# A change to a kernel

A Trainium2 kernel in raw Bass. Each change is traced through the code before it is run; then its result is given, and at the end why.

## The inputs

From the reference program:

~~~python
kernel_name = 'mk_xattn_ffn_d2_seqx_r4_8fef6e'
~~~

The reference program's inputs, by name, type and shape:

~~~text
x: float32 [2, 1024, 256]
ctx_1024: float32 [2, 77, 256]
L0_xattn_Wq: float32 [256, 256]
L0_xattn_bq: float32 [256]
L0_xattn_Wk: float32 [256, 256]
L0_xattn_bk: float32 [256]
L0_xattn_Wv: float32 [256, 256]
L0_xattn_bv: float32 [256]
L0_ffn_w_gate: float32 [1024, 256]
L0_ffn_w_up: float32 [1024, 256]
L0_ffn_w_down: float32 [256, 1024]
L1_xattn_Wq: float32 [256, 256]
L1_xattn_bq: float32 [256]
L1_xattn_Wk: float32 [256, 256]
L1_xattn_bk: float32 [256]
L1_xattn_Wv: float32 [256, 256]
L1_xattn_bv: float32 [256]
L1_xattn_Wo: float32 [256, 256]
L1_xattn_bo: float32 [256]
L1_ffn_Wqkv: float32 [6, 256, 3072]
L1_ffn_q_scale: float32 [6, 64]
L1_ffn_k_scale: float32 [6, 64]
L1_ffn_Wo: float32 [6, 1024, 256]
L1_ffn_ln_g: float32 [6, 256]
L1_ffn_ln_b: float32 [6, 256]
L1_ffn_W1: float32 [6, 256, 1364]
L1_ffn_b1: float32 [6, 1364]
L1_ffn_W2: float32 [6, 682, 256]
L1_ffn_b2: float32 [6, 256]
~~~

## The kernel

This version passes the check below. Parts that the changes do not touch are left out, as marked.

~~~python
from contextlib import ExitStack
import numpy as np
import concourse.bass as bass
from concourse import mybir
F32 = mybir.dt.float32
F32R = mybir.dt.float32r
BF16 = mybir.dt.bfloat16
I32 = mybir.dt.int32
ALU = mybir.AluOpType
ACT = mybir.ActivationFunctionType
AXIS_X = mybir.AxisListType.X
P = 128
SEQS = 2
TOKENS = 1024
TILES = TOKENS // P
DIM = 256
# ... lines 17 to 19 left out
HEADS = 16
# ... lines 21 to 25 left out
HD = 64
ROT = HD // 2
INNER = HEADS * HD
WINDOW = 64
# ... lines 30 to 33 left out
FF = DIM * 4 * 2 // 3
FCH = 6
# ... lines 36 to 42 left out
W1_COLS = KC * 2 * FF
# ... lines 44 to 62 left out
def start_counts(engine, *per_tile, counts=1):
    for semaphore in flat(per_tile):
        engine.sem_inc(semaphore, counts)
class Early:
    def __init__(self, nc, ctx, counters):
        def sb(name, shape, dt=F32):
            return ctx.enter_context(nc.sbuf_tensor(name, shape, dt))
# ... lines 70 to 77 left out
    def cross_tensors(self, nc, ctx, n):
        def sb(name, shape, dt=F32):
            return ctx.enter_context(nc.sbuf_tensor(f"cross{n}_{name}", shape, dt))
# ... lines 81 to 84 left out
        self.seq, tile = index % SEQS, index // SEQS
        self.t = first_tile + tile
        self.before, self.this = before[tile:tile + 2] if before else (self.t + 1, self.t + 2)
        self.last_seq, self.last = 1 - self.seq, (self.this if self.seq else self.before)
# ... lines 89 to 100 left out
        before = [engine.snap(n + 1 + tile) for tile in range(tiles + 1)]
# ... lines 102 to 112 left out
def inverse_std(pool, moments, epsilon, half_power, rstd, moments_ready, normed, rstd_step, before, this):
    pool.wait_ge(moments_ready, this)
    pool.wait_ge(normed, before)
    pool.tensor_tensor(rstd, moments[:, 1:2], epsilon, ALU.add).then_inc(rstd_step, 1)
    pool.wait_ge(rstd_step, before * 2 + 1)
    pool.tensor_tensor(rstd, rstd, half_power, ALU.pow).then_inc(rstd_step, 1)
def cross_attention(nc, stream, ident, early, tensors, score_scale, project, name, wqkv_raw=None, kept=None):
    ctx, counters = ExitStack(), Counters(nc)
    def sb(what, shape, dt=F32):
        return ctx.enter_context(nc.sbuf_tensor(f"{name}_{what}", shape, dt))
    def sem(what):
        return counters.new(f"{name}_{what}")
    def sems(what):
        return [sem(f"{what}{s}") for s in range(SEQS)]
    with counters, ctx:
# ... lines 128 to 147 left out
        qT = [sb(f"qT{s}", [P, KC, P]) for s in range(SEQS)]
# ... lines 149 to 155 left out
        pairs = [ctx.enter_context(nc.psum_tensor(f"{name}_pair{g}", [P, 2, 512], F32)) for g in range(3)]
# ... lines 157 to 160 left out
        loaded, consts_made = early.cross_loaded[1 if project else 0], sem("consts_made")
# ... lines 162 to 168 left out
        qT_ready, qT_copied = sems("qT_ready"), sems("qT_copied")
        scores_ready = [sems("scores_a_ready"), sems("scores_b_ready")]
        top_ready = [sems("top_a_ready"), sems("top_b_ready")]
        lowered = [sems("scores_a_lowered"), sems("scores_b_lowered")]
        probs_ready = [sems("probs_a_ready"), sems("probs_b_ready")]
        probsT_ready = [sems("probsT_a_ready"), sems("probsT_b_ready")]
        probsT_copied = [sems("probsT_a_copied"), sems("probsT_b_copied")]
        o_ready, den_summed, den_inverted, o_normed = \
            [sems(n) for n in ("o_ready", "den_summed", "den_inverted", "o_normed")]
        oT_ready, oT_copied, y_ready = sems("oT_ready"), sems("oT_copied"), sems("y_ready")
# ... lines 179 to 182 left out
        def _(pool):
            start_counts(pool, rstd_step, counts=2)
            pool.memset(half_power[:], -0.5).then_inc(consts_made, 1)
            pool.memset(epsilon[:], 1e-5).then_inc(consts_made, 1)
            pool.wait_ge(consts_made, 3)
# ... lines 188 to 200 left out
            def add_bias(item):
                seq, tile = item.seq, stream_tile(stream, item)
                pool.wait_ge(xn_ready[seq], item.this)
                pool.tensor_tensor(tile, tile, bo, ALU.add).then_inc(biased[seq], 1)
# ... lines 205 to 212 left out
        def _(dve):
            start_counts(dve, last_moments_ready, last_normed)
            start_counts(dve, moments_ready, xn_ready, top_ready, lowered, den_summed, den_inverted, o_normed, added)
            dve.tensor_copy(ident16[:], ident[:]).then_inc(consts_made, 1)
            dve.wait_ge(loaded, LOADS * DMA)
            for seq in range(SEQS):
                dve.wait_ge(kv_ready, seq + 1)
                dve.tensor_tensor(vals[seq][:].rearrange("k h d -> k (h d)"), pairs[seq][0:CTX, 0, 0:DIM],
                                  cx[:, SEQS], ALU.add).then_inc(vals_made, 1)
# ... lines 222 to 236 left out
            def lower_scores(half, item):
                seq, cols = item.seq, slice(half * HALF, (half + 1) * HALF)
                scores = pairs[1 + half][:, :, 0:HALF // 2 * CTX].rearrange("p b (h k) -> p b h k", k=CTX)
                dve.wait_ge(scores_ready[half][seq], item.this)
                dve.tensor_reduce(top[seq][:, cols], scores, AXIS_X, ALU.max).then_inc(top_ready[half][seq], 1)
# ... lines 242 to 247 left out
            def denominators(item):
                seq = item.seq
                for half in range(2):
                    dve.wait_ge(probs_ready[half][seq], item.this)
# ... lines 252 to 270 left out
            def add_output(item):
                if project:
# ... lines 273 to 276 left out
                    dve.tensor_tensor(tile, tile, y_bank, ALU.add).then_inc(added[item.seq], 1)
# ... lines 278 to 297 left out
        def _(act):
# ... lines 299 to 304 left out
            if project:
                act.wait_ge(early.wqkv_loaded, 3 * DMA)
                for n in range(3):
                    cols = slice(n * QKV_COLS // 3, (n + 1) * QKV_COLS // 3)
                    act.activation(early.wqkv_hi[:, cols], wqkv_raw[:, n], ACT.Copy).then_inc(wqkv_hi_done, 1)
# ... lines 310 to 315 left out
            def copy_qT(item):
                seq = item.seq
                act.wait_ge(qT_ready[seq], item.this)
                act.wait_ge(scores_ready[1][seq], item.before)
                for c in range(KC):
                    last = act.activation(qT[seq][:, c, :], q_bank[:, c * P:(c + 1) * P], ACT.Identity, bias=bq[:, c:c + 1])
                last.then_inc(qT_copied[seq], 1)
            def exponentials(half, item):
                seq = item.seq
                act.wait_ge(lowered[half][seq], item.this)
                act.activation(probs[seq][:, half], probs[seq][:, half], ACT.Exp, scale=score_scale)\
                    .then_inc(probs_ready[half][seq], 1)
            def copy_probsT(half, item):
# ... lines 329 to 331 left out
                act.activation(probsT[half][seq][:].rearrange("k h n -> k (h n)"),
                               pairs[0][0:CTX, :, :].rearrange("p b n -> p (b n)"), ACT.Copy)\
                    .then_inc(probsT_copied[half][seq], 1)
            def copy_oT(item):
                if project:
                    act.wait_ge(oT_ready[item.seq], item.this)
                    act.wait_ge(y_ready[item.seq], item.before)
                    act.activation(oT[item.seq][:].rearrange("p c n -> p (c n)"), oT_bank, ACT.Copy)\
                        .then_inc(oT_copied[item.seq], 1)
# ... lines 341 to 355 left out
        def _(pe):
            mm, tr = pe.matmul, pe.transpose
            start_counts(pe, xnT_ready, qT_ready, scores_ready, probsT_ready, o_ready, oT_ready, y_ready)
            pe.wait_ge(loaded, LOADS * DMA)
            pe.wait_ge(consts_made, 3)
# ... lines 361 to 376 left out
            def turn_xn(item):
                pe.wait_ge(xn_ready[item.seq], item.this)
                pe.wait_ge(qT_copied[item.last_seq], item.last)
# ... lines 380 to 389 left out
            def scores(half, item):
                seq = item.seq
                pe.wait_ge(qT_copied[seq], item.this)
# ... lines 393 to 401 left out
                last.then_inc(scores_ready[half][seq], 1)
            def turn_probs(half, item):
                seq = item.seq
                pe.wait_ge(probs_ready[half][seq], item.this)
                if half == 0:
                    pe.wait_ge(probsT_copied[1][item.last_seq], item.last)
                else:
                    pe.wait_ge(probsT_copied[0][seq], item.this)
# ... lines 410 to 412 left out
            def values(item):
                seq = item.seq
                pe.wait_ge(probsT_copied[0][seq], item.this)
                pe.wait_ge(probsT_copied[1][seq], item.this)
# ... lines 417 to 428 left out
            def output(item):
                if project:
                    pe.wait_ge(oT_copied[item.seq], item.this)
# ... lines 432 to 437 left out
def bit_feed_forward(nc, stream, ident, raw, loaded, attn_w, wqkv_loaded):
    ctx, counters = ExitStack(), Counters(nc)
    def sb(what, shape, dt=F32):
        return ctx.enter_context(nc.sbuf_tensor(f"bit_{what}", shape, dt))
    def sem(what):
        return counters.new(f"bit_{what}")
    def sems(what):
        return [sem(f"{what}{s}") for s in range(SEQS)]
    def psum(what, shape, dt=F32):
        return ctx.enter_context(nc.psum_tensor(f"bit_{what}", shape, dt))
    MATRIX = KC * BIT_INNER
    IC = BIT_INNER // P
    with counters, ctx:
# ... lines 451 to 478 left out
        consts_made, setup = sem("consts_made"), sem("setup")
# ... lines 480 to 494 left out
        def _(pool):
            start_counts(pool, rstd_step, counts=2)
            pool.memset(half_power[:], -0.5).then_inc(consts_made, 1)
            pool.memset(epsilon[:], 1e-5).then_inc(consts_made, 1)
            pool.memset(ones[:], 1.0).then_inc(consts_made, 1)
            pool.memset(minus_round[:], -ROUND).then_inc(consts_made, 1)
            pool.wait_ge(consts_made, 5)
# ... lines 502 to 507 left out
        def _(dve):
# ... lines 509 to 511 left out
            dve.tensor_copy(ident16[:], ident[:]).then_inc(consts_made, 1)
# ... lines 513 to 548 left out
            def quantise_x(item):
# ... lines 550 to 558 left out
                dve.tensor_scalar(xq[seq][:], xn[seq][:], -ROUND, None, ALU.add).then_inc(xq_ready[seq], 1)
# ... lines 560 to 578 left out
        def _(act):
# ... lines 580 to 605 left out
            act.wait_ge(consts_made, 5)
            pipeline(act, (1, silu_of_gate), (2, copy_xqT), (0, finish_hq), (0, copy_hqT))
        @block.tensor
        def _(pe):
            mm, tr = pe.matmul, pe.transpose
            start_counts(pe, xqT_ready, gate_ready, up_ready, hqT_ready, down_ready)
            pe.wait_ge(consts_made, 5)
            pe.wait_ge(setup, 1)
            mm(low_banks[0][:, 0:3], ones[:], sums[:], start=True, stop=True).then_inc(total_ready, 1)
# ... lines 615 to 621 left out
            def gate_and_up(item):
                pe.wait_ge(xqT_copied[item.seq], item.this)
                for w, out, ready, freed in ((wg, gate_sum, gate_ready, silu_done), (wu, up_sum, up_ready, h_ready)):
                    pe.wait_ge(freed[item.last_seq], item.last)
                    for n in range(2):
                        for c in range(KC):
                            last = mm(out[:, n, :], xqT[item.seq][:, c, :], w[:, c, n * 512:(n + 1) * 512],
# ... lines 629 to 636 left out
            def down(item):
                pe.wait_ge(hqT_copied[item.seq], item.this)
                for c in range(IC):
                    last = mm(down_sum[item.seq], hqT[item.seq][:, c, :], wd[:, c, :], start=(c == 0), stop=(c == IC - 1))
                last.then_inc(down_ready[item.seq], 1)
            pipeline(pe, (1, gate_and_up), (-1, down), (2, turn_xq), (0, turn_hq))
def local_layers(nc, stream, ident, early, attn_w, ffn_w, rope_tables, depth):
    ctx, counters = ExitStack(), Counters(nc)
    def sb(name, shape, dt=F32):
        return ctx.enter_context(nc.sbuf_tensor(name, shape, dt))
    def sem(name):
        return counters.new(name)
    def sems(name):
        return [sem(f"{name}{s}") for s in range(SEQS)]
    with counters, ctx:
# ... lines 652 to 654 left out
        head_scales = aw[:, WO_COLS:].rearrange("p (k o d) -> p k o d", o=1, d=HD)
# ... lines 656 to 659 left out
        w2 = fw[:, W1_COLS:W1_COLS + W2_COLS].rearrange("p (f n) -> p f n", n=DIM)
        norm_gb = fw[:, W1_COLS + W2_COLS:W1_COLS + W2_COLS + NORM_COLS]
        b1 = fw[:, W1_COLS + W2_COLS + NORM_COLS:FFN_COLS]
# ... lines 663 to 666 left out
        three = sb("three", [P, HEADS])
        newton = sb("newton", [P, HEADS])
        smallest = sb("smallest", [P, HEADS])
        one = sb("one", [P, 1])
# ... lines 671 to 685 stand in the diff
        V = [[sb(f"V{s}{b}", [P, HEADS, HD + 1]) for b in range(2)] for s in range(SEQS)]
# ... lines 687 to 693 stand in the diff
        probs = sb("probs", [P, 2, HALF, P])
        probsT_halves = sb("probsT", [P, 2, HALF, P])
        probsT = [probsT_halves[:, h] for h in range(2)]
        oT_hi, oT_lo = [sb(f"oT_{part}", [P, INNER // P, P], F32R) for part in ("hi", "lo")]
        stage = probs[:, 0].rearrange("p i n -> p (i n)")[:, 0:SPLIT]
        stats = [sb(f"stats{s}", [P, 6]) for s in range(SEQS)]
        moments = [sb(f"moments{s}", [P, 2]) for s in range(SEQS)]
        rstd = [sb(f"rstd{s}", [P, 1]) for s in range(SEQS)]
# ... lines 702 to 709 stand in the diff
        small = [ctx.enter_context(nc.psum_tensor(f"small{s}", [P, 512], F32)) for s in range(SEQS)]
        v_bank, x_bank, y_bank = small[0][:], small[1][:, 0:DIM], small[1][:, DIM:2 * DIM]
        z_bank = [small[0][:, s * DIM:(s + 1) * DIM] for s in range(SEQS)]
        first_xn_bank, xn_bank = pairs[0][:, 0, :], small[1][:]
        attn_w_loaded, tables_loaded = early.attn_rest_loaded, early.tables_loaded
        ffn_w_loaded = sem("ffn_w_loaded")
        consts_made = sem("consts_made")
# ... lines 717 to 719 left out
        xT_copied = sems("xT_copied")
        xT_split = sems("xT_split")
        stage_loaded = sem("stage_loaded")
        w_hi_done = sem("w_hi_done")
# ... lines 724 to 726 left out
        squared = [sems("q_squared"), sems("k_squared")]
        summed = [sems("q_summed"), sems("k_summed")]
        cos_done = [sems("q_cos_done"), sems("k_cos_done")]
        floored_sums = [sems("q_floored_sums"), sems("k_floored_sums")]
        logged = [sems("q_sums_logged"), sems("k_sums_logged")]
        seeded = [sems("q_norms_seeded"), sems("k_norms_seeded")]
        norm_step = [sems("q_norm_step"), sems("k_norm_step")]
        rotated = [sems("q_rotated"), sems("k_rotated")]
        normed = [sems("q_normed"), sems("k_normed")]
        v_copied = sems("v_copied")
        v_mixed = sems("v_mixed")
        qT_ready = sems("qT_ready")
# ... lines 739 to 744 stand in the diff
        probs_ready = [sems("probs_a_ready"), sems("probs_b_ready")]
        probsT_ready = [sems("probsT_a_ready"), sems("probsT_b_ready")]
        probsT_copied = [sems("probsT_a_copied"), sems("probsT_b_copied")]
        o_ready = [sems("o_a_ready"), sems("o_b_ready")]
# ... lines 749 to 751 left out
        oT_copied = sems("oT_copied")
# ... lines 753 to 765 left out
        xnT_copied = sem("xnT_copied")
        xnT_split = sem("xnT_split")
        hidden_ready = [sem(f"hidden_ready{g}") for g in range(3)]
        gelu_done = [sem(f"gelu_done{g}") for g in range(3)]
# ... lines 770 to 776 stand in the diff
                self.seq, self.t, self.before, self.this, self.b = seq, t, before, this, b
        def items(engine, layer_tiles, two, tiles):
            first = engine.snap(layer_tiles + two * 2)
            count = [first] + [engine.snap(first + n) for n in range(1, tiles + 1)]
# ... lines 781 to 803 left out
        def scores_view(g):
            return pairs[g][:, :, :].rearrange("p b (i k) -> p b i k", k=P)
        block = ctx.enter_context(nc.Block())
        @block.sync
        def _(sp):
# ... lines 809 to 815 left out
            with sp.Fori(0, depth) as layer:
                layer_tiles = sp.snap(layer * TILES + 1)
                with sp.Fori(0, TILES // 2) as two:
                    first = sp.snap(layer_tiles + two * 2)
# ... lines 820 to 839 left out
                first = sp.snap(layer_tiles + 1)
                for seq in range(SEQS):
                    sp.wait_ge(attn_added[seq], first)
                    load_shifted(seq, 0, 1)
                with sp.Fori(0, TILES - 1) as t:
                    before = sp.snap(first + t)
# ... lines 846 to 860 left out
        def _(pool):
# ... lines 862 to 865 left out
            pool.memset(half_power[:], -0.5).then_inc(consts_made, 1)
            pool.memset(epsilon[:], 1e-5).then_inc(consts_made, 1)
            pool.memset(three[:], 3.0).then_inc(consts_made, 1)
            pool.memset(smallest[:], 1e-24).then_inc(consts_made, 1)
            pool.memset(one[:], 1.0).then_inc(consts_made, 1)
            for seq in range(SEQS):
# ... lines 872 to 878 stand in the diff
                s, y, z = sums[seq][:, cols], inverse[seq][:, cols], newton[:]
                pool.tensor_tensor(z, y, y, ALU.mult).then_inc(norm_step[i][seq], 1)
                pool.wait_ge(norm_step[i][seq], norms_before + 1)
                pool.tensor_tensor(z, z, s, ALU.mult).then_inc(norm_step[i][seq], 1)
# ... lines 883 to 886 left out
            def add_rotated(i, seq, this):
                pool.wait_ge(cos_done[i][seq], this)
                pool.tensor_tensor(rot[i][:], rot[i][:], sin_part[i][:], ALU.add).then_inc(rotated[i][seq], 1)
            def scale_by_norms(i, seq, this, norms):
                inv = inverse[seq][:, i * HEADS:(i + 1) * HEADS].rearrange("p (h o) -> p h o", o=1)
                pool.wait_ge(norm_step[i][seq], norms)
                pool.wait_ge(rotated[i][seq], this)
                pool.tensor_tensor(rot[i][:], rot[i][:], inv.to_broadcast([P, HEADS, HD]), ALU.mult)\
                    .then_inc(normed[i][seq], 1)
            def scale_tables():
                for i in range(4):
                    pool.tensor_tensor(layer_tables[:, i], layer_tables[:, i],
                                       head_scales[:, i].to_broadcast([P, TILES, HD]), ALU.mult)\
                        .then_inc(tables_scaled, 1)
            def weights_lo(cols, source, done):
                pool.wait_ge(w_hi_done, done)
# ... lines 903 to 907 left out
            with pool.Fori(0, depth) as layer:
                layer_tiles = pool.snap(layer * TILES + 1)
                with pool.Fori(0, TILES) as t:
# ... lines 911 to 914 left out
                    for seq in range(SEQS):
                        add_rotated(0, seq, this)
                        pool.wait_ge(seeded[0][seq], this)
                        refine_norms(0, seq, norms_before)
                        scale_by_norms(0, seq, this, norms)
                        pool.wait_ge(seeded[1][seq], this)
# ... lines 921 to 927 left out
                def start(before, this):
                    inverse_stds(before, this)
                    pool.wait_ge(w1_hi_done, layer + 1)
                    pool.tensor_tensor(w1_lo_cols[:, :], fw[:, 0:W1_COLS], w1_hi_cols[:, :].bitcast(F32), ALU.subtract)\
# ... lines 932 to 934 left out
                    pool.tensor_tensor(hidden[:, FCH - 1, :], ones, ones, ALU.mult).then_inc(ones_made, 1)
# ... lines 936 to 945 left out
        def _(dve):
            start_counts(dve, xT_split, summed, cos_done, top_ready, lowered, oT_split, den_inverted,
                         o_normed, attn_added, moments_ready, xn_ready, xnT_split, floored_sums)
            start_counts(dve, gated, counts=2)
            dve.tensor_copy(ident16[:], ident[:]).then_inc(consts_made, 1)
            dve.wait_ge(consts_made, CONSTS)
            for seq in range(SEQS):
                dve.sem_inc(stream_final[seq], TILES + 1)
            def times_sin(i, item, last, pair=pairs[0]):
                product = pair[:, :, :].rearrange("p b (h d) -> p (b h) d", d=HD)
                sin = layer_tables[:, 2 * i + 1, bass.ds(item.t, 1), :]
                dve.wait_ge(squared[i][item.seq], item.this)
                if last:
                    dve.wait_ge(rotated[i][last.seq], last.this)
                dve.tensor_tensor(sin_part[i][:, :, 0:ROT], product[:, :, ROT:HD],
                                  sin[:, :, 0:ROT].to_broadcast([P, HEADS, ROT]), ALU.mult)
                dve.tensor_tensor(sin_part[i][:, :, ROT:HD], product[:, :, 0:ROT],
                                  sin[:, :, ROT:HD].to_broadcast([P, HEADS, ROT]), ALU.mult)
            def times_cos(i, item, last, pair=pairs[0]):
                product = pair[:, :, :].rearrange("p b (h d) -> p (b h) d", d=HD)
# ... lines 966 to 968 left out
                dve.tensor_tensor(rot[i][:], product, cos.to_broadcast([P, HEADS, HD]), ALU.mult)\
                    .then_inc(cos_done[i][item.seq], 1)
            def sum_squares(i, item):
                seq, cols = item.seq, slice(i * HEADS, (i + 1) * HEADS)
# ... lines 973 to 979 stand in the diff
            def lower_scores(item, half, last):
                seq = item.seq
                cols = slice(half * HALF, (half + 1) * HALF)
                scores = pairs[1 + half][:, :, :].rearrange("p b (i k) -> p (b i) k", k=P)
                dve.wait_ge(scores_ready[half][seq], item.this)
                dve.tensor_reduce(top[:, cols], scores, AXIS_X, ALU.max).then_inc(top_ready[half][seq], 1)
# ... lines 986 to 989 left out
            def values_out(item, last):
                seq = item.seq
                most = pairs[1][:, :, 0:SLOTS * (HD + 1)].rearrange("p b (h d) -> p b h d", d=HD + 1)
                rest = pairs[2][:, 0, 0:(HEADS - 2 * SLOTS) * (HD + 1)].rearrange("p (h d) -> p h d", d=HD + 1)
                dve.wait_ge(o_ready[0][seq], item.this)
                dve.wait_ge(o_ready[1][seq], item.this)
                dve.reciprocal(rden[:, 0:2 * SLOTS].rearrange("p (b h o) -> p b h o", b=2, o=1), most[:, :, :, HD:HD + 1])
                dve.reciprocal(rden[:, 2 * SLOTS:HEADS].rearrange("p (h o) -> p h o", o=1), rest[:, :, HD:HD + 1])\
# ... lines 998 to 1000 left out
                dve.tensor_tensor(values_sum[:, 0:2 * SLOTS].rearrange("p (b h) d -> p b h d", b=2), most[:, :, :, 0:HD],
                                  rden[:, 0:2 * SLOTS].rearrange("p (b h o) -> p b h o", b=2, o=1)
                                  .to_broadcast([P, 2, SLOTS, HD]), ALU.mult)
                dve.tensor_tensor(values_sum[:, 2 * SLOTS:HEADS], rest[:, :, 0:HD],
                                  rden[:, 2 * SLOTS:HEADS].rearrange("p (h o) -> p h o", o=1)
                                  .to_broadcast([P, HEADS - 2 * SLOTS, HD]), ALU.mult).then_inc(o_normed[seq], 1)
            def split_xT(item):
                seq = item.seq
                dve.wait_ge(xT_copied[seq], item.this)
# ... lines 1010 to 1013 left out
            def split_oT(item):
                dve.wait_ge(oT_copied[item.seq], item.this)
                dve.tensor_tensor(oT_lo[:].rearrange("p c n -> p (c n)"),
                                  pairs[1][:, :, :].rearrange("p b n -> p (b n)"),
# ... lines 1018 to 1025 left out
            with dve.Fori(0, depth) as layer:
# ... lines 1027 to 1087 left out
                def step(t, before, this, following):
# ... lines 1089 to 1092 left out
                    for f in range(FCH):
# ... lines 1094 to 1098 left out
                        if f == FCH - 1:
                            dve.wait_ge(ones_made, layer + 1)
                        dve.scalar_tensor_tensor(hidden[0:n, f, :], pairs[g][0:n, f % 2, 0:DIM],
                                                 b1[0:n, f:f + 1], gate[0:n, f, :], ALU.add, ALU.mult)\
# ... lines 1103 to 1109 left out
                    for seq in range(SEQS):
                        dve.wait_ge(xs_loaded[seq], next_loaded)
                        dve.tensor_tensor(stream[:, seq, bass.ds(t + 1, 1), :],
                                          stream[:, seq, bass.ds(t + 1, 1), :],
                                          z_bank[seq].rearrange("p (o n) -> p o n", o=1), ALU.add)\
# ... lines 1115 to 1119 left out
        def _(act):
            def copy_xT(item):
                act.wait_ge(xT_ready[item.seq], item.this)
                act.wait_ge(v_ready[item.seq], item.before * 2)
                act.activation(xT_hi[item.seq], x_bank.rearrange("p (c n) -> p c n", c=KC), ACT.Copy)\
# ... lines 1125 to 1133 stand in the diff
                seq, cols = item.seq, slice(i * HEADS, (i + 1) * HEADS)
                act.wait_ge(floored_sums[i][seq], item.this)
                act.wait_ge(normed[i][seq], item.before)
                act.activation(inverse[seq][:, cols], sums[seq][:, cols], ACT.Ln).then_inc(logged[i][seq], 1)
                act.wait_ge(logged[i][seq], item.this)
                act.activation(inverse[seq][:, cols], inverse[seq][:, cols], ACT.Exp, scale=-0.5)\
                    .then_inc(seeded[i][seq], 1)
            def copy_values(half, item):
# ... lines 1142 to 1144 left out
                act.activation(V[seq][item.b][:, half * HALF:(half + 1) * HALF, 0:HD],
                               v_bank.rearrange("p (h d) -> p h d", d=HD), ACT.Copy).then_inc(v_copied[seq], 1)
            def mix_values(item):
                seq, b = item.seq, item.b
                act.wait_ge(v_copied[seq], item.this * 2)
                act.dma_start(V[seq][1 - b][0:WINDOW], V[seq][b][0:WINDOW]).then_inc(v_mixed[seq], DMA)
            def copy_qT(item, last):
                act.wait_ge(qT_ready[item.seq], item.this)
                if last:
                    act.wait_ge(scores_ready[1][last.seq], last.this)
                act.activation(qT.rearrange("p c n -> p (c n)"),
                               pairs[0][:, :, :].rearrange("p b n -> p (b n)"), ACT.Copy)\
# ... lines 1157 to 1165 stand in the diff
            def copy_probsT(item, half, last):
                act.wait_ge(probsT_ready[half][item.seq], item.this)
                act.wait_ge(o_ready[half][1 - item.seq], last)
# ... lines 1169 to 1175 stand in the diff
                act.wait_ge(stage_loaded, loads)
                act.activation(wqkv_hi_cols[:, cols], source, ACT.Copy).then_inc(w_hi_done, 1)
            def wo_leading(layers):
                act.wait_ge(attn_w_loaded, layers * DMA)
                act.activation(wo_hi_cols[:, :], aw[:, 0:WO_COLS], ACT.Copy).then_inc(wo_hi_done, 1)
            copy_xT(AttentionItem(0, 0, 1, 2, 0))
            wo_leading(1)
            with act.Fori(0, depth) as layer:
# ... lines 1184 to 1191 left out
                def start(first, second):
                    for i in range(2):
                        square(i, first, None, pairs[i])
                        seed_norms(i, first)
                    copy_values(0, first)
                    copy_values(1, first)
                    copy_xT(second)
                    act.wait_ge(wo_lo_done, layer + 1)
                    copy_qT(first, None)
                    mix_values(first)
                def step(previous, item, following, second):
# ... lines 1203 to 1205 left out
                        square(0, following, item)
                    copy_kT(item)
                    if following:
                        copy_values(0, following)
# ... lines 1210 to 1215 stand in the diff
                    copy_probsT(item, 0, last)
                    exponentials(item, 1)
                    copy_probsT(item, 1, last)
                    if not following:
                        act.wait_ge(ffn_w_loaded, (layer + 1) * DMA)
                        act.wait_ge(scores_ready[1][1], this)
                        act.activation(w1_hi_cols[:, :], fw[:, 0:W1_COLS], ACT.Copy).then_inc(w1_hi_done, 1)
# ... lines 1223 to 1230 left out
                    act.activation(oT_hi[:].rearrange("p c n -> p (c n)"),
                                   pairs[1][:, :, :].rearrange("p b n -> p (b n)"), ACT.Copy)\
                        .then_inc(oT_copied[seq], 1)
                    if following:
                        mix_values(following)
                def scaled_xnT(bank, before, this):
# ... lines 1237 to 1247 left out
                    act.activation(x_hi[:], xnT, ACT.Copy).then_inc(xnT_copied, 1)
                attention(act, layer_tiles, start, step)
                act.preload_act_table(ACT.Gelu)
                def start(before, this):
                    layer_end = act.snap(layer_tiles + TILES)
                    following = act.snap((layer + 1) % DEPTH)
                    for seq in range(SEQS):
                        for i in range(2):
                            act.wait_ge(summed[i][seq], layer_end)
# ... lines 1257 to 1259 left out
                def step(t, before, this, following):
                    chunks = [act.snap(before * 2 + 1), act.snap(before * 2 + 2)]
                    stage_loads = act.snap(before * DMA)
                    for f in range(FCH):
# ... lines 1264 to 1266 left out
                        act.activation(gate[0:n, f, :], pairs[g][0:n, f % 2, DIM:2 * DIM], ACT.Gelu,
                                       bias=b1[0:n, FCH + f:FCH + f + 1]).then_inc(gelu_done[g], 1)
# ... lines 1269 to 1276 left out
        def _(pe):
            mm, tr = pe.matmul, pe.transpose
            def turn_x(item, loads):
                pe.wait_ge(xs_loaded[item.seq], loads)
                for c in range(KC):
                    final = tr(x_bank[:, c * P:(c + 1) * P], xs[item.seq][:, c * P:(c + 1) * P], ident[:])
                final.then_inc(xT_ready[item.seq], 1)
            def project(out, seq, at):
                hi, lo, w_hi, w_lo = xT_hi[seq], xT_lo[seq], wqkv_hi[:, :, at:at + 512], wqkv_lo[:, :, at:at + 512]
                for c in range(KC):
                    mm(out, hi[:, c, :], w_hi[:, c, :], start=(c == 0), stop=False)
                    mm(out, hi[:, c, :], w_lo[:, c, :], start=False, stop=False)
                    final = mm(out, lo[:, c, :], w_hi[:, c, :], start=False, stop=(c == KC - 1))
                return final
            def query_or_key(i, item, pair=pairs[0]):
                for n in range(2):
                    final = project(pair[:, n, :], item.seq, i * INNER + n * 512)
                final.then_inc(qk_ready[i][item.seq], 1)
            def value_half(half, item):
                project(v_bank, item.seq, 2 * INNER + half * 512).then_inc(v_ready[item.seq], 1)
            def turn(g, rows, ready):
                for c in range(INNER // P):
                    final = tr(pairs[g][:, c // 4, (c % 4) * P:(c % 4 + 1) * P], rows[:, c * P:(c + 1) * P], ident[:])
                final.then_inc(ready, 1)
            def output(item, part, parts):
                chunks = INNER // P // parts
                for c in range(part * chunks, (part + 1) * chunks):
                    mm(y_bank, oT_hi[:, c, :], wo_hi[:, c, :], start=(c == 0), stop=False)
                    mm(y_bank, oT_hi[:, c, :], wo_lo[:, c, :], start=False, stop=False)
                    final = mm(y_bank, oT_lo[:, c, :], wo_hi[:, c, :], start=False, stop=(c == INNER // P - 1))
                if part == parts - 1:
                    final.then_inc(y_ready[item.seq], 1)
            def turn_k(item):
                pe.wait_ge(normed[1][item.seq], item.this)
                turn(2, rot[1][:].rearrange("p h d -> p (h d)"), kT_ready[item.seq])
            def turn_q(item):
# ... lines 1313 to 1319 stand in the diff
                    mm(view[:, odd], ident16[:], mask, start=True, stop=False, skip_group_check=True)
# ... lines 1321 to 1332 stand in the diff
                    (pairs[2][:, 0], head - 2 * SLOTS)
                return bank[:, at * (HD + 1):(at + 1) * (HD + 1)]
            def values(item, half):
                seq, b = item.seq, item.b
                for odd in range(2):
                    for i in range(HALF // 2):
                        at, head = odd * (HALF // 2) + i, half * HALF + 2 * i + odd
                        out = value_slot(head)
                        mm(out[0:WINDOW, :], probsT[half][:, at, 0:WINDOW], V[seq][1 - b][:, head, :],
                           start=True, stop=True)
                        final = mm(out[WINDOW:P, :], probsT[half][:, at, WINDOW:P], V[seq][b][:, head, :],
                                   start=True, stop=True)
                return final
            start_counts(pe, xT_ready, qk_ready, qT_ready, kT_ready, scores_ready, probsT_ready, o_ready,
                         oT_ready, y_ready, xnT_ready, z_ready)
            start_counts(pe, hidden_ready, v_ready, counts=2)
            pe.wait_ge(consts_made, CONSTS)
            pe.wait_ge(early.band_loaded, DMA)
            turn_x(AttentionItem(0, 0, 1, 2, 0), LOAD)
            with pe.Fori(0, depth) as layer:
                layer_tiles = pe.snap(layer * TILES + 1)
                def start(first, second):
                    loads = pe.snap((first.before + layer_tiles - 1) * LOAD)
                    pe.wait_ge(xT_split[first.seq], first.this)
                    pe.wait_ge(w_lo_done, layer_tiles + 1)
                    query_or_key(0, first)
                    query_or_key(1, first, pairs[1])
                    for seq in range(SEQS):
                        pe.wait_ge(stream_final[seq], layer_tiles + TILES)
                    value_half(0, first)
                    pe.wait_ge(v_copied[first.seq], first.before * 2 + 1)
                    value_half(1, first)
                    turn_x(second, loads)
                    turn_q(first)
                def step(previous, item, following, second):
                    seq, this = item.seq, item.this
                    last = item.before if seq == 0 else this
                    pe.wait_ge(qT_copied[seq], this)
# ... lines 1371 to 1379 left out
                    pe.wait_ge(kT_copied[seq], this)
# ... lines 1381 to 1389 left out
                    pe.wait_ge(probs_ready[0][seq], this)
# ... lines 1391 to 1395 left out
                    pe.wait_ge(probsT_copied[0][seq], this)
                    values(item, 0).then_inc(o_ready[0][seq], 1)
                    pe.wait_ge(probs_ready[1][seq], this)
# ... lines 1399 to 1401 left out
                    if previous:
                        if second:
                            pe.wait_ge(xT_split[second.seq], second.this)
# ... lines 1405 to 1408 left out
                    pe.wait_ge(probsT_copied[1][seq], this)
# ... lines 1410 to 1497 left out
def finish(nc, stream, kept, out):
    with (nc.sbuf_tensor("kept_rows", [P, SEQS, TILES, DIM], F32) as rows, Counters(nc) as counters,
# ... lines 1500 to 1502 left out
        def _(sp):
            for seq in range(SEQS):
                sp.dma_start(rows[:, seq], kept[seq].rearrange("(t p) n -> p t n", p=P)).then_inc(kept_loaded, DMA)
            for seq in range(SEQS):
                sp.wait_ge(summed_up, seq + 1)
                sp.dma_start(out[seq].rearrange("(t p) n -> p t n", p=P), rows[:, seq]).then_inc(out_stored, DMA)
# ... lines 1509 to 1515 left out
def build(nc, x, ctx_rows, xattn0, bit_w, xattn1, attn_w, ffn_w, rope, band, causal, head_rows, out):
    kept = nc.dram_tensor("kept", (SEQS, TOKENS, DIM), F32, kind="Internal").ap()
    with Counters(nc) as loads, ExitStack() as ctx:
        stream = ctx.enter_context(nc.sbuf_tensor("stream", [P, SEQS, TILES + 1, DIM], F32))
        ident = ctx.enter_context(nc.sbuf_tensor("ident", [P, P], F32))
# ... lines 1521 to 1556 left out
def lay_out(x):
    def rows(w):
# ... lines 1559 to 1622 left out
~~~

## The check

Each version is built for the chip and then run in the instruction-level simulator with its race detector on. The run must end, and the outputs must be finite and agree with the reference within bounds. A version can fail by a data race, a semaphore race, a deadlock, NaN or inf, wrong values, a read of memory that it has not written, or a refusal by the build. The simulator fills memory that was never written with NaN and refuses most reads of bytes that still belong to an earlier tile.

## Change 1, to the kernel above

~~~diff
--- before.py
+++ after.py
@@ -671,15 +671,15 @@
         xs = [sb(f"xs{s}", [P, DIM]) for s in range(SEQS)]
         x_hi, x_lo = [sb(f"x_{part}", [P, KC, SEQS, P], F32R) for part in ("hi", "lo")]
         xT_hi, xT_lo = [[part[:, :, s, :] for s in range(SEQS)] for part in (x_hi, x_lo)]
-        work = sb("work", [P, 2, HEADS, HD])
-        sq = [work[:, i] for i in range(2)]
+        work = sb("work", [P, FCH * SEQS * P])
+        sq = work[:, 0:INNER].rearrange("p (h d) -> p h d", d=HD)
         sums = [sb(f"sums{s}", [P, 2 * HEADS]) for s in range(SEQS)]
         inverse = [sb(f"inverse{s}", [P, 2 * HEADS]) for s in range(SEQS)]
         attention_only = nc.sbuf_base
         rot = [sb(f"rot{i}", [P, HEADS, HD]) for i in range(2)]
         sin_part = [sb(f"sin_part{i}", [P, HEADS, HD]) for i in range(2)]
-        kT_by_buffer = [[sb(f"kT{s}{b}", [P, HEADS // 2, P]) for s in range(SEQS)] for b in range(2)]
-        kT = [[kT_by_buffer[b][s] for b in range(2)] for s in range(SEQS)]
+        w1_rest = sb("w1_rest", [P, 2 * W1_COLS - 4 * INNER])
+        kT = [sb(f"kT{s}", [P, HEADS // 2, P + WINDOW]) for s in range(SEQS)]
         qT = aw[:, 0:INNER].rearrange("p (c n) -> p c n", n=P)
         values_sum = aw[:, INNER:2 * INNER].rearrange("p (h d) -> p h d", d=HD)
         assert 2 * INNER <= WO_COLS
@@ -687,7 +687,7 @@
         w1_hi_cols, w1_lo_cols = [nc.alloc_sbuf_tensor_at(f"w1_{part}", [P, W1_COLS], F32R,
                                                          offset=attention_only + i * W1_COLS * 4)
                                   for i, part in enumerate(("hi", "lo"))]
-        assert 2 * W1_COLS <= (len(rot) + len(sin_part) + SEQS) * INNER
+        assert 2 * W1_COLS <= (len(rot) + len(sin_part)) * INNER + w1_rest.shape[1]
         w1_hi, w1_lo = [part[:, :].rearrange("p (c n) -> p c n", c=KC) for part in (w1_hi_cols, w1_lo_cols)]
         top = sb("top", [P, HEADS])
         rden = sb("rden", [P, HEADS])
@@ -702,8 +702,7 @@
         xn = [sb(f"xn{s}", [P, DIM]) for s in range(SEQS)]
         xnT = probs[:, 1].rearrange("p i n -> p (i n)")[:, 0:KC * SEQS * P]\
             .rearrange("p (c s n) -> p c s n", c=KC, s=SEQS)
-        gate = work[:, :, :, :].rearrange("p i h d -> p (i h d)")[:, 0:FCH * SEQS * P]\
-            .rearrange("p (f n) -> p f n", f=FCH)
+        gate = work[:, :].rearrange("p (f n) -> p f n", f=FCH)
         hidden = probsT_halves[:, :, :, :].rearrange("p h i n -> p (h i n)")[:, 0:FCH * SEQS * P]\
             .rearrange("p (f n) -> p f n", f=FCH)
         pairs = [ctx.enter_context(nc.psum_tensor(f"pair{g}", [P, 2, 512], F32)) for g in range(3)]
@@ -739,6 +738,7 @@
         qT_copied = sems("qT_copied")
         kT_ready = sems("kT_ready")
         kT_copied = sems("kT_copied")
+        past_kept = sems("past_keys_kept")
         scores_ready = [sems("scores_a_ready"), sems("scores_b_ready")]
         top_ready = [sems("top_a_ready"), sems("top_b_ready")]
         lowered = [sems("scores_a_lowered"), sems("scores_b_lowered")]
@@ -770,7 +770,7 @@
         gated = [sem(f"gated{g}") for g in range(3)]
         z_ready = sems("z_ready")
         stream_final = sems("stream_final")
-        CONSTS = 6 + 6 * SEQS
+        CONSTS = 6 + 5 * SEQS
         LOAD = 3 * DMA
         class AttentionItem:
             def __init__(self, seq, t, before, this, b):
@@ -872,7 +872,7 @@
                 for b in range(2):
                     pool.memset(V[seq][b][:, :, 0:HD], 0.0).then_inc(consts_made, 1)
                     pool.memset(V[seq][b][:, :, HD:HD + 1], 1.0).then_inc(consts_made, 1)
-                    pool.memset(kT[seq][b][:], 0.0).then_inc(consts_made, 1)
+                pool.memset(kT[seq][:], 0.0).then_inc(consts_made, 1)
             pool.wait_ge(consts_made, CONSTS)
             def refine_norms(i, seq, norms_before):
                 cols = slice(i * HEADS, (i + 1) * HEADS)
@@ -973,7 +973,7 @@
                 s = sums[seq][:, cols]
                 dve.wait_ge(squared[i][seq], item.this)
                 dve.wait_ge(norm_step[i][seq], item.before * NORM_OPS)
-                dve.tensor_reduce(s, sq[i], AXIS_X, ALU.add).then_inc(summed[i][seq], 1)
+                dve.tensor_reduce(s, sq, AXIS_X, ALU.add).then_inc(summed[i][seq], 1)
                 dve.wait_ge(summed[i][seq], item.this)
                 dve.wait_ge(normed[i][seq], item.before)
                 dve.tensor_tensor(s, s, smallest[:], ALU.max).then_inc(floored_sums[i][seq], 1)
@@ -1125,9 +1125,11 @@
                     .then_inc(xT_copied[item.seq], 1)
             def square(i, item, last, pair=pairs[0]):
                 act.wait_ge(qk_ready[i][item.seq], item.this)
-                if last:
-                    act.wait_ge(summed[i][last.seq], last.this)
-                act.activation(sq[i].rearrange("p h d -> p (h d)"),
+                if i:
+                    act.wait_ge(summed[0][item.seq], item.this)
+                elif last:
+                    act.wait_ge(summed[1][last.seq], last.this)
+                act.activation(sq.rearrange("p h d -> p (h d)"),
                                pair[:, :, :].rearrange("p b n -> p (b n)"), ACT.Square)\
                     .then_inc(squared[i][item.seq], 1)
             def seed_norms(i, item):
@@ -1157,9 +1159,13 @@
                     .then_inc(qT_copied[item.seq], 1)
             def copy_kT(item):
                 act.wait_ge(kT_ready[item.seq], item.this)
-                act.wait_ge(scores_ready[1][item.seq], item.before)
-                act.activation(kT[item.seq][item.b][:].rearrange("p c n -> p (c n)"),
-                               pairs[2][:, :, :].rearrange("p b n -> p (b n)"), ACT.Copy).then_inc(kT_copied[item.seq], 1)
+                act.wait_ge(past_kept[item.seq], item.before)
+                act.activation(kT[item.seq][:, :, 0:P], pairs[2][:, :, :].rearrange("p b (c n) -> p (b c) n", n=P),
+                               ACT.Copy).then_inc(kT_copied[item.seq], 1)
+            def keep_past(item):
+                act.wait_ge(scores_ready[1][item.seq], item.this)
+                act.activation(kT[item.seq][:, :, P:P + WINDOW], kT[item.seq][:, :, WINDOW:P], ACT.Copy)\
+                    .then_inc(past_kept[item.seq], 1)
             def exponentials(item, half):
                 act.wait_ge(lowered[half][item.seq], item.this)
                 act.activation(probs[:, half], probs[:, half], ACT.Exp).then_inc(probs_ready[half][item.seq], 1)
@@ -1169,7 +1175,7 @@
                 act.activation(probsT[half].rearrange("p i n -> p (i n)"),
                                pairs[1 + half][:, :, :].rearrange("p b n -> p (b n)"), ACT.Copy)\
                     .then_inc(probsT_copied[half][item.seq], 1)
-            start_counts(act, w_hi_done, xT_copied, squared, logged, seeded, qT_copied, kT_copied, probs_ready, probsT_copied, oT_copied,
+            start_counts(act, w_hi_done, xT_copied, squared, logged, seeded, qT_copied, kT_copied, past_kept, probs_ready, probsT_copied, oT_copied,
                          xnT_scaled, xnT_copied)
             start_counts(act, gelu_done, v_copied, counts=2)
             def weights_hi(cols, source, loads):
@@ -1210,6 +1216,7 @@
                     if second:
                         copy_xT(second)
                     exponentials(item, 0)
+                    keep_past(item)
                     if following:
                         seed_norms(0, following)
                         square(1, following, item)
@@ -1313,7 +1320,7 @@
                 pe.wait_ge(normed[0][item.seq], item.this)
                 turn(0, rot[0][:].rearrange("p h d -> p (h d)"), qT_ready[item.seq])
             def scores(item, half):
-                seq, b = item.seq, item.b
+                seq = item.seq
                 view = scores_view(1 + half)
                 mask = masks[:, bass.ds(item.t, 1), :].to_broadcast([P, HALF // 2, P])
                 for odd in range(2):
@@ -1321,12 +1328,12 @@
                 for i in range(HALF // 2):
                     for odd in range(2):
                         rows, c = slice(odd * HD, (odd + 1) * HD), half * (HALF // 2) + i
-                        q, k, k_before = qT[rows, c, :], kT[seq][b][rows, c, :], kT[seq][1 - b][rows, c, :]
+                        q, k = qT[rows, c, :], kT[seq][rows, c, :]
+                        own_and_past = k.rearrange("p (s w) -> p s w", w=WINDOW)[:, 0:3:2, :]
                         first, second = view[0:WINDOW, odd, i, :], view[WINDOW:P, odd, i, :]
                         kw = dict(start=False, stop=True, skip_group_check=True)
-                        mm(first[:, 0:WINDOW], q[:, 0:WINDOW], k[:, 0:WINDOW], **kw)
-                        mm(first[:, WINDOW:P], q[:, 0:WINDOW], k_before[:, WINDOW:P], **kw)
-                        final = mm(second, q[:, WINDOW:P], k, **kw)
+                        mm(first, q[:, 0:WINDOW], own_and_past, **kw)
+                        final = mm(second, q[:, WINDOW:P], k[:, 0:P], **kw)
                 final.then_inc(scores_ready[half][seq], 1)
             def value_slot(head):
                 bank, at = (pairs[1][:, head // SLOTS], head % SLOTS) if head < 2 * SLOTS else \
~~~

### Trace

1. Hunks in order.
- `work` becomes `[P, FCH * SEQS * P]`, and `sq` becomes one view of its first INNER columns.
- `kT_by_buffer` goes. `w1_rest` is added under the w1 overlay, and `kT` becomes one `[P, 8, 192]` tensor per sequence.
- The overlay assert and `gate` are rewritten.
- Two semaphores `past_kept` are added, and CONSTS becomes 6 + 5*SEQS. There is one kT memset per sequence.
- `sum_squares` reads the shared `sq`, and `square` has new waits.
- `copy_kT` writes columns 0:128 after `past_kept`. `keep_past` is new, is started by `start_counts(act, ...)`, and is called after `exponentials(item, 0)`.
- `scores` uses one 3-D moving operand for own and past keys.

2. Overlay arithmetic. FF = 256*4*2//3 = 682. The 128-partition split of DIM gives KC = 2, so W1_COLS = 2728 and both halves take 5456 columns. `rot` and `sin_part` give 4*1024 = 4096, and `w1_rest` gives 5456 - 4096 = 1360. The assert reads 5456 <= 5456 and holds. The four 4096-byte tensors precede `w1_rest` directly after `attention_only`, so w1_lo ends at its last column. Does w1 now overwrite `kT`? No: `kT` is allocated after `w1_rest`.

3. Space. `work` falls from 2048 to 1536 columns, kT falls from 4096 to 3072, and `w1_rest` adds 1360. The net is 176 columns, or 704 bytes, less per partition. `gate` needs 6*256 = 1536 columns, exactly `work`.

4. Constants. The five printed pool memsets before the sequence loop plus `ident16` on DVE make 6. Each sequence adds four V memsets and one kT memset, 5. Total 16 = 6 + 5*2. The wait neither overshoots nor hangs.

5. The shared `sq`. Can `square(1, x)` overwrite squares of `square(0, x)` that DVE has not summed? It waits `act.wait_ge(summed[0][item.seq], item.this)`, and `summed` is raised by the reduce that reads `sq`. Can `square(0, following, item)` overwrite key squares of `item`? It waits `summed[1][last.seq], last.this`, which is that item's key reduce. For tile 0 of sequence 0 with this = 2, `summed` starts at 1 and reaches 2 after one reduce, so the value is exact.

6. Does the new wait in `square(1)` hang? In `start`, `square(0)` is followed by `seed_norms(0)`, which waits `floored_sums[0]`. DVE raises that after its own `dve.wait_ge(summed[i][seq], item.this)`. In `step`, `seed_norms(0, following)` also stands just before `square(1, following, item)`. So the new wait is already met whenever it is reached. `square(0, following, item)` waits on a key sum whose squares ACT made earlier. That wait stood in the other index's call before, and DVE reaches `sum_squares(1, item)` without needing `square(0, following)` unless its hidden order puts the next query first. `seed_norms(1, item)` also lies before this point: it is printed in `start`, while its place in `step` is left out.

7. Layer borders. `square(0, first, None)` has no wait on a previous item. The last item's key sum was awaited by `act.wait_ge(summed[i][seq], layer_end)` in the feed-forward start, before `gate` was written over `work`. Gate reads by DVE precede the hidden layer and the z output, and thus the next projection behind `qk_ready`. Formerly `sq[0]` covered the same 1024 columns and had the same order, so the first square gains no new bytes.

8. Key layout. `k` is 64 rows by 192 columns, viewed as three blocks of 64; `0:3:2` takes blocks 0 and 2. Block 0 is own keys 0:64, and block 2 is columns 128:192, filled by `keep_past` from columns 64:128 of the previous tile. The old code put own keys in output columns 0:64 and `k_before[:, WINDOW:P]` in 64:128. The same order results, so the unchanged `mask` still matches. The second half reads `k[:, 0:P]`, the whole current tile.

9. Operand legality of `mm(first, q[:, 0:WINDOW], own_and_past, **kw)`. The output has 64 partitions by 128 columns; the moving operand is 64 by 2 by 64, also 128 columns, with partitions still in dim 0 and a later step of 128 elements inside the 192-column row. The Trainium skill's SBUF page says later dims are element steps along the partition, and this one stays within the row. Output rank 2 meets moving rank 3; the counts agree, but whether the builder compares ranks is not printed. Row and column positions are unchanged, and `start=False` still adds to the bits set by the mask matmul over the same columns.

10. First trip of the key buffer. Tile 0: this = 2, before = 1. `copy_kT` waits `past_kept` >= 1, met by `start_counts`. PE waits CONSTS before any work, so the pool memset precedes `kT_ready` and this copy. Block 2 is zero from the memset, so it is finite and written. `scores` reads after `kT_copied` >= 2. `keep_past` waits `scores_ready[1]` >= 2, then raises `past_kept` to 2. Tile 1 waits `past_kept` >= 2.

11. Races on `kT`. Does `keep_past` read columns 64:128 before its own engine's copy has landed? `scores_ready[1]` comes from PE after its wait on `kT_copied`, so the copy is complete. Does it overwrite block 2 while PE still reads? Half 0 is before half 1 in PE order; the Trainium skill states that matmuls complete in program order, so the last one's increment covers all reads. Does the next copy overwrite columns 64:128 under `keep_past`? `act.wait_ge(past_kept[item.seq], item.before)` closes that. The next `scores` is ordered behind it through `kT_copied`. The wait dropped from `copy_kT`, `scores_ready[1]` before, is implied by `past_kept`.

12. Middle and last tiles. Tile 4 of layer 0 has this = 6, before = 5; five completed items leave `past_kept` at 1 + 4 = 5 before it, counting tiles 0 to 3. `keep_past(item)` is not under `if following`, so the last item also raises it. At the next layer, before = 9 and `past_kept` is 1 + 8 = 9. Block 2 then holds tile 7 of the preceding layer. The old code likewise left buffer 1 holding that tile for `k_before` at tile 0, so the masked columns receive the same finite data. Step 10's count for tile 0 holds for every layer.

13. Deadlock through `keep_past`. ACT now waits for scores half 1 before `copy_probsT(item, 0, last)`. Could PE issue half 1 only after `probsT_copied[0]`? After that wait PE's lines are `values(item, 0)` and directly the wait on `probs_ready[1]`, which itself depends on half-1 scores. So half 1 is issued before the `probsT_copied[0]` wait. Before that, PE's printed waits are `qT_copied`, `kT_copied` and `probs_ready[0]`, all produced ahead of `keep_past` on ACT (the place of this item's `copy_qT` is hidden, but qT is needed for the half-0 scores that ACT already awaited). No cycle follows from printed lines; lines 1381-1389 and 1391-1395 are left out.

14. Shape of the copies. `copy_kT` reads `pairs[2]` as (b c) n with b step 512 and c step 128, which merges to 8 by 128. The destination is 8 by 128 with row step 192. `keep_past` is 8 by 64 on both sides, without overlap. ACT may read PSUM and write SBUF.

15. Weighing. No fault is found. The riskiest new access is the write of block 2 by `keep_past`; `act.wait_ge(scores_ready[1][item.seq], item.this)` closes it before, and the `past_kept` wait closes it after. Residual doubt lies in the rank of the stepped moving operand and the unprinted step order. The forecast is a pass.

Verdict before the run: it passes the check (chance of passing: 85 in 100).

### Result

The version passed the check. It also gave the right result on a Trainium2 chip.

## Why change 1 passed

A near version read memory that it had not written, or went out of bounds:

~~~text
RuntimeError: Attempt to read data for sbuf tensor kT0 (id: 177) accessed memory that's potentially conflicting with
  - w1_lo_3112 (line 686, 
~~~

From that version to this one (the hunks that bear on the fault; 4 others are left out):

~~~diff
--- before.py
+++ after.py
@@ -679,4 +679,5 @@
         rot = [sb(f"rot{i}", [P, HEADS, HD]) for i in range(2)]
         sin_part = [sb(f"sin_part{i}", [P, HEADS, HD]) for i in range(2)]
+        w1_rest = sb("w1_rest", [P, 2 * W1_COLS - 4 * INNER])
         kT = [sb(f"kT{s}", [P, HEADS // 2, P + WINDOW]) for s in range(SEQS)]
         qT = aw[:, 0:INNER].rearrange("p (c n) -> p c n", n=P)
@@ -687,5 +688,5 @@
                                                          offset=attention_only + i * W1_COLS * 4)
                                   for i, part in enumerate(("hi", "lo"))]
-        assert 2 * W1_COLS <= (len(rot) + len(sin_part)) * INNER + SEQS * HEADS // 2 * (P + WINDOW)
+        assert 2 * W1_COLS <= (len(rot) + len(sin_part)) * INNER + w1_rest.shape[1]
         w1_hi, w1_lo = [part[:, :].rearrange("p (c n) -> p c n", c=KC) for part in (w1_hi_cols, w1_lo_cols)]
         top = sb("top", [P, HEADS])
~~~

The new key layout carries block 2 of each `kT` from one tile to the next, and at tile 0 of each later layer from the last tile of the layer before. `copy_kT` rewrites only `0:P`, so those bytes must survive the writes from `attention_only` on: w1_hi in the last attention step, w1_lo at the start of the feed-forward. They take 5456 columns; `rot` and `sin_part` hold 4096. The line `w1_rest = sb("w1_rest", [P, 2 * W1_COLS - 4 * INNER])` adds 1360, so the overlay ends exactly where `kT` begins.

In the near version `kT` stood there itself and its assert counted `kT` as overlay room: 4096 + 3072 = 7168. w1_lo, columns 2728 to 5456, then covers 1360 of kT0's 1536 columns and none of kT1's, which starts at 5632. The printed part of the message names just kT0 and w1_lo. It is cut off and does not name the reader; likely it is the `scores` matmul on block 2 at a later layer's tile 0.

The kernel before the change also overlaid keys, but only buffers with b = 0, rewritten in full before use; `k_before` at tile 0 read b = 1, placed beyond the overlay.

The deciding rule comes from the message and the code: bytes kept across the feed-forward must lie outside the overlay. Within a layer, the `scores_ready[1]` wait in `keep_past` and the `past_kept` wait in `copy_kT` guard block 2.

The trace in hindsight. Step 2 decided it: w1_lo ends at the last column of `w1_rest`, and step 12 noted that block 2 outlives a layer. The trace did not join the two as the reason for `w1_rest`, and named `keep_past` as riskiest instead.

False in step 12: "five completed items leave past_kept at 1 + 4 = 5"; four items, tiles 0 to 3, are complete, and the value 5 is right. Also false there: "Step 10's count for tile 0 holds for every layer"; the next layer has before = 9, this = 10, and only the relation `past_kept` = before carries over.

Steps 6 and 13 rested partly on left-out step order, and step 11's half order too. The pass settles those for this build, and the rank doubt of step 9.

To carry over. When a change makes a buffer carry data across a phase that overlays other tensors on the same SBUF, add up the overlay's columns and check that the kept bytes start beyond its end. A size assert that counts the buffer as overlay room does not show that.
